# A change to a kernel

A Trainium2 kernel in raw Bass. Each change is traced through the code before it is run; then its result is given, and at the end why.

## The inputs

The reference program's inputs, by name, type and shape:

~~~text
x: float32 [3125, 256]
src: int32 [53125]
dst: int32 [53125]
L0_gnn_w: float32 [1]
L0_gnn_W1: float32 [64, 256]
L0_gnn_W2: float32 [32, 64]
L0_gnn_W3: float32 [256, 32]
L0_mix_Wq: float32 [256, 256]
L0_mix_Wkv: float32 [512, 256]
L0_mix_Wproj: float32 [256, 256]
L0_mix_bproj: float32 [256]
L0_ffn_router_w: float32 [8, 256]
L0_ffn_w1: float32 [8, 256, 256]
L0_ffn_b1: float32 [8, 256]
L0_ffn_w2: float32 [8, 256, 256]
L0_ffn_b2: float32 [8, 256]
~~~

## The kernel

This version passes the check below. Parts that the changes do not touch are left out, as marked.

~~~python
from contextlib import ExitStack
import concourse.bass as bass
import concourse.mybir as mybir
from concourse.alu_op_type import AluOpType as ALU
F32, F16, BF16 = mybir.dt.float32, mybir.dt.float16, mybir.dt.bfloat16
I32, U32 = mybir.dt.int32, mybir.dt.uint32
ACT = mybir.ActivationFunctionType
AX_X = mybir.AxisListType.X
N, D = 3125, 256
NE = 53125
TP = 125
NT = N // TP
J = 5
G = NT // J
EC = NE // TP
P = 128
BT = 18
ST = NT * BT
H1, H2 = 64, 32
NX = 8
HD = 32
EPS = 1e-5
PU = 5
BATCHES = EC // PU
OB = 4
HALF = (EC + 1) // 2
MAGIC = 12582912.0
CA, CB = 3 * TP, 2 * TP
SPAN = [(0, CA), (CA, CA + CB)]
NOWHERE = 600.0
SPILL_BANKS = [(0, 7), (7, 13), (13, 19), (19, 25)]
assert EC % PU == 0 and BATCHES % OB == 1 and NT % 2 == 1 and ST <= 512
def build(nc, a, out):
    ztab = nc.dram_tensor("ztab", (N, 3 * H1), BF16, kind="Internal").ap()
    with ExitStack() as ctx:
        def sb(name, shape, dt=F32):
            return ctx.enter_context(nc.sbuf_tensor(name, shape, dt))
        def sem(name):
            return ctx.enter_context(nc.semaphore(name))
        bank = [ctx.enter_context(nc.psum_tensor(f"bank{i}", [P, 512], F32)) for i in range(8)]
        m0, m1, h0, h1, y0, y1, agg_ps, lg_ps = bank
        yslot = [b[0:TP, 0:D] for b in (y0, y1)]
        hbank = (m0, m1, h0)
        c0, c1 = h1, lg_ps
        by_token = [c0[0:TP, 0:D], c0[0:TP, D:2 * D], c1[0:TP, 0:D], c1[0:TP, D:2 * D], c0[0:TP, 0:D]]
        xb = sb("xb", [TP, NT, D])
        z = sb("z", [TP, NT, H1])
        class Region:
            def __init__(self, name, words):
                self.t, self.at, self.words = sb(name, [P, words]), 0, words
            def restart(self):
                self.at = 0
                return self
            def take(self, rows, n, dt=F32):
                words = n if dt in (F32, I32) else (n + 1) // 2
                v = self.t[0:rows, self.at:self.at + words]
                self.at += words
                assert self.at <= self.words
                return v if dt == F32 else v.bitcast(dt)[:, 0:n]
        r = Region("region_xn", NT * D)
        xnT_all = r.take(P, NT * 2 * TP)
        r.restart()
        tT = r.take(P, 2 * J * TP).rearrange("p (k n) -> p k n", k=2)
        hT = r.take(P, 4 * J * TP).rearrange("p (s f n) -> p s f n", s=2, f=2)
        h1T = r.take(H1, J * TP)
        h2T = r.take(H2, J * TP)
        combT = r.take(NX, J * TP)
        r = Region("region_buckets", NT * EC + 1)
        flat_boh = r.take(TP, NT * EC, F16)
        flat_cnt = r.take(TP, NT * EC, F16)
        boh = flat_boh.rearrange("p (b c) -> p b c", b=NT)
        cnt = flat_cnt.rearrange("p (b c) -> p b c", b=NT)
        r.restart()
        moh = r.take(TP, OB * PU * ST, F16).rearrange("p (b u n) -> p b u n", b=OB, u=PU)
        eqh = r.take(TP, OB * P * PU, F16).rearrange("p (b n u) -> p b n u", b=OB, u=PU)
        soh1 = r.take(TP, OB * P * PU, F16).rearrange("p (b u n) -> p b u n", b=OB, u=PU)
        soh2 = r.take(TP, OB * P * PU, F16).rearrange("p (b n u) -> p b n u", b=OB, u=PU)
        r.restart()
        x2 = r.take(TP, J * D).rearrange("p (j d) -> p j d", j=J)
        tk = r.take(TP, J * D).rearrange("p (j d) -> p j d", j=J)
        acc = r.take(TP, J * D).rearrange("p (j d) -> p j d", j=J)
        mctx = r.take(P, 2 * P).rearrange("p (c n) -> p c n", c=2)
        eq = r.take(P, 4 * TP).rearrange("p (s n) -> p s n", s=2)
        qp = r.take(P, 4 * TP).rearrange("p (s n) -> p s n", s=2)
        den = r.take(P, 4 * TP).rearrange("p (s n) -> p s n", s=2)
        qn = r.take(P, 4 * TP).rearrange("p (s n) -> p s n", s=2)
        hs = r.take(TP, J * H1).rearrange("p (j h) -> p j h", j=J)
        noh = r.take(P, 2 * TP * BT, BF16).rearrange("p (s n c) -> p s n c", s=2, c=BT)
        r = Region("region_rows", J * BT * 3 * H1 // 2)
        prod = r.take(TP, NT * HALF).rearrange("p (b c) -> p b c", b=NT)
        xn = r.take(TP, 2 * D).rearrange("p (s d) -> p s d", s=2)
        kb = r.take(TP, 2 * D).rearrange("p (s d) -> p s d", s=2)
        vb = r.take(TP, 2 * D).rearrange("p (s d) -> p s d", s=2)
        ek = r.take(TP, 2 * D).rearrange("p (s d) -> p s d", s=2)
        r.restart()
        spill_rows = r.take(TP, 3 * H1, BF16).rearrange("p (s h) -> p s h", s=3)
        spill_rhs = r.take(TP, 3 * NT * H1, BF16).rearrange("p (s b h) -> p s b h", s=3, b=NT)
        spill_oh = r.take(TP, TP, BF16)
        spill_in = r.take(TP, NT, BF16)
        spill_dst = r.take(TP, 1, I32)
        r.restart()
        rows = r.take(P, J * BT * 3 * H1, BF16).rearrange("p (r s h) -> p r s h", r=J * BT, s=3)
        r = Region("region_w1", NX * 2 * D)
        zparts = r.take(TP, NT * 3 * H1, BF16).rearrange("p (t s h) -> p t s h", t=NT, s=3)
        zrest = r.take(TP, NT * H1).rearrange("p (t h) -> p t h", t=NT)
        r.restart()
        w1 = r.take(P, NX * 2 * D).rearrange("p (e k f) -> p e k f", e=NX, k=2)
        r = Region("region_w2", NX * 2 * D)
        src = r.take(TP, EC, I32)
        dst = r.take(TP, EC, I32)
        rnd = r.take(TP, EC)
        tile_of = r.take(TP, EC, F16)
        local = r.take(TP, EC)
        val1 = r.take(TP, EC)
# ... lines 115 to 117 left out
        place_row = r.take(TP, EC, F16)
        spilled = r.take(TP, EC)
        place_col = odd
        spill_tile = pos
        r.restart()
        w2 = r.take(P, NX * 2 * D).rearrange("p (e k f) -> p e k f", e=NX, k=2)
        xnT = sb("xnT", [P, 2, 2, TP])
        wq = sb("wq", [P, 2, D])
        wkv = sb("wkv", [P, 2, 2 * D])
        wp = sb("wp", [P, 2, D])
        w1g = sb("w1g", [P, 2, H1])
        w2g = sb("w2g", [H1, H2])
        w3g = sb("w3g", [H2, D])
        rw = sb("rw", [P, 2, NX])
        b1 = sb("b1", [P, NX, 2])
        b2 = sb("b2", [NX, D])
        bp = sb("bp", [1, D])
        wself = sb("wself", [TP, 1])
        ident = sb("ident", [P, P])
        before = sb("before", [TP, TP])
        ones = sb("ones", [TP, TP])
        same_head = sb("same_head", [P, P])
        zeros = sb("zeros", [P, 512], BF16)
# ... lines 141 to 171 left out
        ex = sb("ex", [TP, J, NX])
        exs = sb("exs", [TP, J])
        pw = sb("pw", [TP, J, 2])
        pws = sb("pws", [TP, J])
        pick = sb("pick", [TP, 2, J, NX])
        comb = sb("comb", [TP, J, NX])
        edges_in, gnn_in, mix_in, ffn_in, wx_in = map(sem, ("edges_in", "gnn_in", "mix_in", "ffn_in", "wx_in"))
        x_in = [sem(f"x_in{g}") for g in range(G)]
        pool_set, pool_step, dve_step, act_step = map(sem, ("pool_set", "pool_step", "dve_step", "act_step"))
        stats_done, std_done, shift_done, xn_done = map(sem, ("stats_done", "std_done", "shift_done", "xn_done"))
        t1_ready, t1_copied, z_ready, z_copied = map(sem, ("t1_ready", "t1_copied", "z_ready", "z_copied"))
        zpart0_done, zrest_done, zpart1_done, zparts_done, ztab_stored = map(sem, (
            "zpart0_done", "zrest_done", "zpart1_done", "zparts_done", "ztab_stored"))
        counts_ready, totals_ready, eqh_ready, moh_ready, oh_ready, oh2_ready, oh_used, placed, slots_done = map(sem, (
            "counts_ready", "totals_ready", "eqh_ready", "moh_ready", "oh_ready", "oh2_ready", "oh_used", "placed", "slots_done"))
        spill_known, spill_landed, spill_ready, spill_summed, spill_total, spill_added, values_free = map(sem, (
            "spill_known", "spill_landed", "spill_ready", "spill_summed", "spill_total", "spill_added",
            "values_free"))
        spill_step, stats2_done = map(sem, ("spill_step", "stats2_done"))
        xnT_kept, xn_added, kv_ready, kv_read, ek_done, k_done, ctx_used = map(sem, (
            "xnT_kept", "xn_added", "kv_ready", "kv_read", "ek_done", "k_done", "ctx_used"))
        ctx_ready, ctx_masked, mout_ready, mout_done = map(sem, (
            "ctx_ready", "ctx_masked", "mout_ready", "mout_done"))
        q_ready, eq_done, qp_done, den_ready, den_read, den_inv, qn_done, mix_ready, mix_added = map(sem, (
            "q_ready", "eq_done", "qp_done", "den_ready", "den_read", "den_inv", "qn_done", "mix_ready",
            "mix_added"))
        landed = [sem(f"landed{j}") for j in range(J)]
        noh_ready, bucket_used = map(sem, ("noh_ready", "bucket_used"))
        hs_done, g1_ready, g1_done, g2_ready, g2_done, g3_ready, x2_done = map(sem, (
            "hs_done", "g1_ready", "g1_done", "g2_ready", "g2_done", "g3_ready", "x2_done"))
        var2_done, std2_done, tk_done, t3_ready, tT_done = map(sem, (
            "var2_done", "std2_done", "tk_done", "t3_ready", "tT_done"))
        lg_ready, top_done, ex_done, comb_done, ct_ready, ct_done, b2_ready, acc_set = map(sem, (
            "lg_ready", "top_done", "ex_done", "comb_done", "ct_ready", "ct_done", "b2_ready", "acc_set"))
        h_ready, h_done, y_ready, y_read, stored = map(sem, ("h_ready", "h_done", "y_ready", "y_read", "stored"))
        dst_copied = sem("dst_copied")
        passed = sem("passed")
        def tile(x, t):
            return x[:, bass.ds(t, 1), :].rearrange("p a d -> p (a d)")
        def columns(v, n, w):
            return v[:, bass.ds(n * PU, PU)].rearrange("p (a u) -> p a u", a=1).to_broadcast([TP, w, PU])
        block = ctx.enter_context(nc.Block())
        @block.sync
        def _(sp):
            sp.sem_inc(stored, 16)
            sp.dma_start(src, a["src"].rearrange("(p c) -> p c", p=TP)).then_inc(edges_in, 16)
            sp.dma_start(dst, a["dst"].rearrange("(p c) -> p c", p=TP)).then_inc(edges_in, 16)
            for g in range(G):
                sp.dma_start(xb[:, g * J:(g + 1) * J, :],
                             a["x"].rearrange("(g t p) d -> g p t d", p=TP, g=G)[g]).then_inc(x_in[g], 16)
            sp.dma_start(w1g[:], a["W1T"].rearrange("(k p) h -> p k h", p=P)).then_inc(gnn_in, 16)
            sp.dma_start(wself[:], a["w"].rearrange("(a b) -> a b", a=1).to_broadcast([TP, 1])).then_inc(gnn_in, 16)
            sp.dma_start(w2g[:], a["W2T"]).then_inc(gnn_in, 16)
            sp.dma_start(w3g[:], a["W3T"]).then_inc(gnn_in, 16)
            sp.dma_start(wkv[:], a["WkvT"].rearrange("(k p) h -> p k h", p=P)).then_inc(mix_in, 16)
            sp.dma_start(wq[:], a["WqT"].rearrange("(k p) h -> p k h", p=P)).then_inc(mix_in, 16)
            sp.dma_start(wp[:], a["WpT"].rearrange("(k p) h -> p k h", p=P)).then_inc(mix_in, 16)
            sp.dma_start(bp[:], a["bp"].rearrange("(a d) -> a d", a=1)).then_inc(mix_in, 16)
            sp.dma_start(rw[:], a["rT"].rearrange("(k p) h -> p k h", p=P)).then_inc(ffn_in, 16)
            sp.dma_start(b1[:], a["b1T"].rearrange("p (e k) -> p e k", e=NX)).then_inc(ffn_in, 16)
            sp.dma_start(b2[:], a["b2"]).then_inc(ffn_in, 16)
            sp.wait_ge(zparts_done, 1)
            sp.dma_start(ztab.rearrange("(t p) h -> p t h", p=TP),
                         zparts.rearrange("p t s h -> p t (s h)")).then_inc(ztab_stored, 16)
            sp.wait_ge(ztab_stored, 16)
            sp.dma_start(w1, a["w1"].rearrange("e (k p) f -> p e k f", p=P)).then_inc(wx_in, 16)
            sp.wait_ge(values_free, 1)
            sp.dma_start(w2, a["w2"].rearrange("e (k p) f -> p e k f", p=P)).then_inc(wx_in, 16)
            with sp.Fori(0, G) as i:
                sp.wait_ge(y_read, (i + 1) * NX * J + 2)
                sp.dma_start(out.rearrange("(g j p) d -> g p j d", p=TP, j=J)[bass.ds(i, 1), :, :, :]
                             .rearrange("g p j d -> p (g j) d"), acc).then_inc(stored, 16)
                sp.wait_ge(stored, (i + 2) * 16)
                sp.sem_inc(passed, 1)
        @block.gpsimd
        def _(pool):
            nc.gpsimd.memset(ident[:], 0.0).then_inc(pool_step, 1)
            nc.gpsimd.memset(before[:], 1.0).then_inc(pool_step, 1)
            nc.gpsimd.memset(same_head[:], 1.0).then_inc(pool_step, 1)
# ... lines 251 to 276 left out
            def attention_in(t, s):
                pool.wait_ge(xn_done, t + 1)
                pool.sem_inc(passed, 1)
                nc.gpsimd.tensor_tensor(tile(xb, t), tile(xb, t), xn[:, s, :], ALU.add).then_inc(xn_added, 1)
                pool.wait_ge(t1_copied, t + 3)
                nc.gpsimd.tensor_copy(xnT_all[:, bass.ds(t * (2 * TP), 2 * TP)],
                                      xnT[:, s, :, :].rearrange("p k n -> p (k n)")).then_inc(xnT_kept, 1)
                pool.wait_ge(ek_done, t + 1)
                nc.gpsimd.tensor_tensor(kb[:, s, :], kb[:, s, :], ek[:, s, :], ALU.add).then_inc(k_done, 1)
# ... lines 286 to 289 left out
            def second_value(n, b):
                pool.wait_ge(eqh_ready, n + 1)
                pool.sem_inc(passed, 1)
                nc.gpsimd.tensor_tensor(soh2[:, b, :, :], eqh[:, b, :, :], columns(val2, n, P), ALU.mult
                                        ).then_inc(oh2_ready, 1)
# ... lines 295 to 326 left out
        def _(act):
# ... lines 328 to 331 left out
            def normalize(t, s):
                act.wait_ge(xn_added, t + 1)
                nc.scalar.activation(xn[:, s, :], tile(xb, t), ACT.Identity, scale=rstd[:, bass.ds(t, 1)],
                                     bias=shift[:, bass.ds(t, 1)]).then_inc(xn_done, 1)
            def copy_transposed(t, s):
                act.wait_ge(t1_ready, t + 1)
                act.wait_ge(kv_ready, t + 1)
                act.wait_ge(xnT_kept, t + 1)
                nc.scalar.copy(xnT[:, s, :, :], (m0, m1)[s][:, 0:CB].rearrange("p (k n) -> p k n", k=2)
                               ).then_inc(t1_copied, 1)
            def copy_z(t, s):
                act.wait_ge(z_ready, t + 1)
                nc.scalar.copy(tile(z, t), (h0, h1)[s][0:TP, 0:H1]).then_inc(z_copied, 1)
            def k_and_v(t, s):
                kv = (y0, y1)[s]
# ... lines 347 to 349 left out
                nc.scalar.activation(kb[:, s, :], kv[0:TP, 0:D], ACT.Relu)
                nc.scalar.copy(vb[:, s, :], kv[0:TP, D:2 * D]).then_inc(kv_read, 1)
                act.wait_ge(act_step, t + 1)
                nc.scalar.activation(ek[:, s, :], ek[:, s, :], ACT.Exp, scale=-1.0).then_inc(ek_done, 1)
# ... lines 354 to 359 left out
            def step(t, s):
                copy_transposed(t + 1, 1 - s)
                normalize(t + 2, s)
                copy_z(t, s)
                k_and_v(t, s)
# ... lines 365 to 373 left out
            act.wait_ge(z_copied, NT + 2)
            nc.scalar.copy(zparts[:, :, 0, :], z[:]).then_inc(zpart0_done, 1)
            def first_value(n, b):
                act.wait_ge(eqh_ready, n + 1)
                for u in range(PU):
                    last = nc.scalar.activation(soh1[:, b, u, :], eqh[:, b, :, u], ACT.Copy,
                                                scale=val1[:, bass.ds(n * PU + u, 1)])
                last.then_inc(oh_ready, 1)
            with act.Fori(0, BATCHES // OB // 2) as i:
                for b in range(OB):
                    first_value(i * OB + b, b)
            act.wait_ge(zrest_done, 1)
            nc.scalar.copy(zparts[:, :, 1, :], zrest).then_inc(zpart1_done, 1)
            with act.Fori(BATCHES // OB // 2, BATCHES // OB) as i:
                for b in range(OB):
                    first_value(i * OB + b, b)
            first_value(BATCHES - 1, 0)
            for c in range(2):
                act.wait_ge(mout_ready, c + 1)
                nc.scalar.copy(mout[:, c, :], (m0, m1)[c][:, 0:D]).then_inc(mout_done, 1)
            def q_half(t, s):
                act.wait_ge(q_ready, t + 1)
                act.wait_ge(qp_done, t + 1)
                nc.scalar.activation(eq[:, s, :], (m0, m1)[s][:, 0:CB], ACT.Relu, scale=-1.0).then_inc(act_step, 1)
                act.wait_ge(act_step, t + (NT + 1))
                nc.scalar.activation(eq[:, s, :], eq[:, s, :], ACT.Exp, scale=-1.0).then_inc(eq_done, 1)
            with act.Fori(0, NT // 2) as i:
                for s in range(2):
                    q_half(i * 2 + s, s)
            q_half(NT - 1, 0)
            def relu_g1(g):
                act.wait_ge(g1_ready, g + 1)
                nc.scalar.activation(h1T[:, 0:CA], c0[0:H1, 0:CA], ACT.Relu)
                nc.scalar.activation(h1T[:, CA:CA + CB], c1[0:H1, 0:CB], ACT.Relu).then_inc(g1_done, 1)
            def relu_g2(g):
                act.wait_ge(g2_ready, g + 1)
                nc.scalar.activation(h2T[:, 0:CA], c0[0:H2, 0:CA], ACT.Relu)
                nc.scalar.activation(h2T[:, CA:CA + CB], c1[0:H2, 0:CB], ACT.Relu).then_inc(g2_done, 1)
            def token_scale(g):
                act.wait_ge(var2_done, g + 1)
                nc.scalar.activation(std2[:], mv2[:, :, 1], ACT.Sqrt, bias=epsc[:]).then_inc(std2_done, 1)
            def copy_tokens(g):
                for k, (pa, pb) in enumerate(((c0, c1), (y0, y1))):
                    act.wait_ge(t3_ready, g * 2 + (k + 1))
                    nc.scalar.copy(tT[:, k, 0:CA], pa[:, 0:CA])
                    last = nc.scalar.copy(tT[:, k, CA:CA + CB], pb[:, 0:CB])
                last.then_inc(tT_done, 1)
            relu_g1(0)
            relu_g2(0)
            token_scale(0)
            copy_tokens(0)
            def group(i, following):
                def gelu(e):
                    act.wait_ge(y_ready, i * (NX * J) + max(e, 1) * J)
                    for f in range(2):
                        for v, (lo, hi) in enumerate(SPAN):
                            n = 4 * e + 2 * f + v
                            act.wait_ge(h_ready, i * (4 * NX) + (n + 1))
                            nc.scalar.activation(hT[:, e % 2, f, lo:hi], hbank[n % 3][:, 0:hi - lo], ACT.Gelu,
                                                 bias=b1[:, e, f:f + 1]).then_inc(h_done, 1)
                act.wait_ge(top_done, i + 1)
                nc.scalar.activation(ex[:], ex[:], ACT.Exp).then_inc(ex_done, 1)
                gelu(0)
                gelu(1)
                act.wait_ge(ct_ready, i + 1)
                nc.scalar.copy(combT[:, 0:CA], c0[0:NX, 0:CA])
                nc.scalar.copy(combT[:, CA:CA + CB], c1[0:NX, 0:CB]).then_inc(ct_done, 1)
                for e in range(2, NX):
                    gelu(e)
                    if following is not None and e == 6:
                        relu_g1(following)
                        relu_g2(following)
                if following is not None:
                    token_scale(following)
                    copy_tokens(following)
            with act.Fori(0, G - 1) as i:
# ... lines 450 to 452 left out
        def _(dve):
            step = [0]
            def link(ins):
                step[0] += 1
                ins.then_inc(dve_step, 1)
                dve.wait_ge(dve_step, step[0])
            dve.wait_ge(edges_in, 32)
            link(nc.vector.tensor_scalar(rnd, src, 1.0 / TP, 0.5 / TP - 0.5, ALU.mult, ALU.add))
            link(nc.vector.tensor_scalar(tile_of, rnd, MAGIC, -MAGIC, ALU.add, ALU.add))
# ... lines 462 to 485 left out
            nc.vector.tensor_tensor(edges_of[:, 1:NT], end[:, 1:NT], end[:, 0:NT - 1],
                                    ALU.subtract).then_inc(counts_ready, 1)
            dve.wait_ge(totals_ready, 1)
            above, total = agg_ps[0:TP, 0:NT], agg_ps[0:TP, NT:2 * NT]
# ... lines 490 to 522 left out
            dve.wait_ge(zpart0_done, 1)
            nc.vector.tensor_tensor(zrest, z[:], zparts[:, :, 0, :], ALU.subtract).then_inc(zrest_done, 1)
            with dve.Fori(5, 12) as i:
                for b in range(OB):
                    place(i * OB + b, b)
            dve.wait_ge(gnn_in, 64)
            nc.vector.tensor_scalar(z[:], z[:], wself[:, 0:1], None, ALU.mult)
            dve.wait_ge(zpart1_done, 1)
            nc.vector.tensor_tensor(zparts[:, :, 2, :], zrest, zparts[:, :, 1, :],
                                    ALU.subtract).then_inc(zparts_done, 1)
            with dve.Fori(12, BATCHES // OB) as i:
                for b in range(OB):
                    place(i * OB + b, b)
            place(BATCHES - 1, 0)
            dve.wait_ge(placed, 1)
            got1, got2 = h0[:, 0:ST], h1[:, 0:ST]
            link(nc.vector.tensor_scalar(slot_odd[:], got2, float(P), None, ALU.is_ge))
# ... lines 540 to 542 left out
            with dve.If(dve.value_load(spill[0:1, 0:1], min_val=0, max_val=1) > 0):
# ... lines 544 to 557 left out
                for (b0, b1_), ps in zip(SPILL_BANKS, (m0, m1, y0, y1)):
                    last = nc.vector.tensor_tensor(
                        z[:, b0:b1_, :], z[:, b0:b1_, :],
                        ps[0:TP, 0:(b1_ - b0) * H1].rearrange("p (b h) -> p b h", h=H1), ALU.add)
                last.then_inc(spill_added, 1)
                dve.wait_ge(spill_added, 1)
            dve.sem_inc(values_free, 1)
            dve.wait_ge(ctx_ready, 1)
            for c in range(2):
                nc.vector.tensor_tensor(mctx[:, c, :], lg_ps[:, c * P:(c + 1) * P], same_head[:], ALU.mult)
            link(nc.vector.tensor_copy(ksum[:], lg_ps[:, 2 * P:2 * P + 2]))
            for c in range(2):
                last = nc.vector.tensor_scalar(ksb[:, c, :], same_head[:], ksum[:, c:c + 1], None, ALU.mult)
            last.then_inc(ctx_masked, 1)
            def q_whole(t, s):
                dve.wait_ge(eq_done, t + 1)
                dve.wait_ge(qn_done, t + 1)
                nc.vector.scalar_tensor_tensor(qp[:, s, :], (m0, m1)[s][:, 0:CB], 0.0, eq[:, s, :],
                                               ALU.max, ALU.add).then_inc(qp_done, 1)
            def divide(t, s):
                dve.wait_ge(den_ready, t + 3)
                dve.wait_ge(mix_ready, t + 1)
                nc.vector.tensor_scalar(den[:, s, :], (h0, h1)[s][:, 0:CB], 1e-6, None, ALU.max).then_inc(den_read, 1)
                dve.wait_ge(den_read, t + 3)
                nc.vector.reciprocal(den[:, s, :], den[:, s, :]).then_inc(den_inv, 1)
                dve.wait_ge(den_inv, t + 1)
                nc.vector.tensor_tensor(qn[:, s, :], den[:, s, :], qp[:, s, :], ALU.mult).then_inc(qn_done, 1)
            def mix_add(t, s):
                dve.wait_ge(mix_ready, t + 3)
                nc.vector.tensor_tensor(tile(xb, t), tile(xb, t), yslot[s], ALU.add).then_inc(mix_added, 1)
            def q_step(t, s):
                q_whole(t + 1, 1 - s)
                divide(t, s)
                mix_add(t - 1, 1 - s)
# ... lines 592 to 606 left out
            def node_onehots(g, j):
                dve.wait_ge(bucket_used, g * J + J + max(j - 1, 0))
                dve.sem_inc(passed, 1)
                sources = slot_src[:, bass.ds(g * (J * BT) + j * BT, BT)]
                nc.vector.tensor_tensor(noh[:, j % 2, :, :], iota_node[:],
                                        sources.rearrange("p (a c) -> p a c", a=1).to_broadcast([P, TP, BT]),
                                        ALU.is_equal).then_inc(noh_ready, 1)
# ... lines 614 to 618 left out
            def chain(ins):
                count[0] += 1
                ins.then_inc(dve_step, 1)
                dve.wait_ge(dve_step, count[1] * CHAIN + (link0 + count[0]))
            def add_self(g):
                dve.wait_ge(bucket_used, g * J + 2 * J)
                dve.sem_inc(passed, 1)
                nc.vector.tensor_tensor(hs, z[:, bass.ds(g * J, J), :],
                                        agg_ps[0:TP, 0:J * H1].rearrange("p (j h) -> p j h", j=J),
                                        ALU.add).then_inc(hs_done, 1)
            def add_graph(g, tiles):
                for j in tiles:
                    dve.wait_ge(g3_ready, g * J + (2, 2, 4, 4, 5)[j])
                    nc.vector.scalar_tensor_tensor(x2[:, j, :], by_token[j], 0.0, tile(xb, g * J + j),
                                                   ALU.max, ALU.add).then_inc(x2_done, 1)
                for j in tiles:
                    dve.wait_ge(x2_done, g * J + (j + 1))
                    last = nc.vector.bn_stats(stats2[:, j, :], x2[:, j, :]).then_inc(stats2_done, 1)
            def variance(g):
                dve.wait_ge(stats2_done, g * J + J)
                dve.sem_inc(passed, 1)
                for j in range(J):
                    last = nc.vector.bn_aggr(mv2[:, j, :], stats2[:, j, :])
                last.then_inc(var2_done, 1)
            def normalize_tokens(g):
                dve.wait_ge(std2_done, g + 1)
                chain(nc.vector.reciprocal(rstd2[:], std2[:]))
                chain(nc.vector.scalar_tensor_tensor(shift2[:], mv2[:, :, 0], -1.0, rstd2[:], ALU.mult, ALU.mult))
                for j in range(J):
                    last = nc.vector.tensor_scalar(tk[:, j, :], x2[:, j, :], rstd2[:, j:j + 1], shift2[:, j:j + 1],
                                                   ALU.mult, ALU.add)
                last.then_inc(tk_done, 1)
            add_self(0)
            add_graph(0, range(J))
            variance(0)
            normalize_tokens(0)
            link0, count[0] = link0 + count[0], 0
            dve.sem_inc(y_read, 2)
            def group(i, following):
                count[:] = [0, i]
                dve.wait_ge(y_read, i * (NX * J) + 2)
                dve.wait_ge(lg_ready, i + 1)
                chain(nc.vector.tensor_copy(lg[:].rearrange("p j x -> p (j x)"), c0[0:TP, 0:J * NX]))
                dve.sem_inc(passed, 1)
                for j in range(J):
                    last = nc.vector.max(top[:, j, :], lg[:, j, :])
                chain(last)
                dve.sem_inc(passed, 1)
                for j in range(J):
                    nc.vector.max_index(top_at[:, j, :], top[:, j, :], lg[:, j, :])
                nc.vector.tensor_tensor(ex[:], top[:], top[:, :, 0:1].to_broadcast([TP, J, NX]),
                                        ALU.subtract).then_inc(top_done, 1)
                dve.wait_ge(top_done, i + 1)
                chain(nc.vector.tensor_copy(top_atf[:], top_at[:]))
# ... lines 673 to 693 left out
                dve.wait_ge(stored, i * 16 + 16)
                dve.wait_ge(tk_done, i + 1)
                chain(nc.vector.tensor_tensor(acc, x2, tk, ALU.add))
                for j in range(J):
# ... lines 698 to 700 left out
                def add_expert(e, tiles):
                    for j in tiles:
                        q = e * J + j
                        dve.wait_ge(y_ready, i * (NX * J) + (q + J + 1))
                        if e > 0:
                            dve.wait_ge(y_read, i * (NX * J) + (q - J + 3))
                        nc.vector.scalar_tensor_tensor(acc[:, j, :], yslot[q % 2], comb[:, j, e:e + 1], acc[:, j, :],
                                                       ALU.mult, ALU.add).then_inc(y_read, 1)
                if following is None:
                    for e in range(NX):
# ... lines 711 to 714 left out
                for e in range(NX - 1):
                    add_expert(e, range(J))
                    if e + 2 < J:
                        node_onehots(following, e + 2)
                    if e == 4:
                        add_self(following)
                    if e == 5:
                        add_graph(following, range(4))
                add_graph(following, [4])
                variance(following)
                add_expert(NX - 1, range(2))
                normalize_tokens(following)
                add_expert(NX - 1, range(2, J))
                assert count[0] == CHAIN, count[0]
            with dve.Fori(0, G - 1) as i:
                group(i, i + 1)
            group(G - 1, None)
        @block.tensor
        def _(pe):
            def zero(ps, start):
                w = ps.shape[-1]
                return nc.tensor.matmul(ps, zeros[:, 0:ps.shape[0]], zeros[:, 0:w], start=start, stop=not start,
                                        skip_group_check=True)
            pe.sem_inc(oh_used, OB)
# ... lines 739 to 747 left out
            def transpose(t, s):
                pe.wait_ge(xn_done, t + 1)
                pe.wait_ge(t1_copied, t + 1)
                for k in range(2):
                    last = nc.tensor.transpose((m0, m1)[s][:, k * TP:(k + 1) * TP],
                                               xn[:, s, k * P:(k + 1) * P], ident[0:TP, 0:TP])
                last.then_inc(t1_ready, 1)
# ... lines 755 to 775 left out
            def step(t, s):
                transpose(t + 1, 1 - s)
                z_k_v(t, s)
                context(t - 1, 1 - s)
            transpose(0, 0)
            transpose(1, 1)
            pe.wait_ge(gnn_in, 64)
            pe.wait_ge(mix_in, 64)
            z_k_v(0, 0)
            with pe.Fori(0, 2) as i:
# ... lines 786 to 817 left out
            zero(got[0], False)
            zero(got[1], False).then_inc(placed, 1)
            pe.wait_ge(kv_read, NT + 2)
            pe.wait_ge(spill_known, 1)
# ... lines 822 to 843 left out
            def queries(t, s):
                pe.wait_ge(qp_done, t + 1)
                for c in range(2):
                    for k in range(2):
                        last = nc.tensor.matmul((m0, m1)[s][:, c * TP:(c + 1) * TP], wq[:, k, c * P:(c + 1) * P],
                                                xnT_all[:, bass.ds(t * (2 * TP) + k * TP, TP)],
                                                start=(k == 0), stop=(k == 1))
                last.then_inc(q_ready, 1)
            def denominators(t, s):
                pe.wait_ge(qp_done, t + 3)
                pe.wait_ge(den_read, t + 1)
                for c in range(2):
                    last = nc.tensor.matmul((h0, h1)[s][:, c * TP:(c + 1) * TP], ksb[:, c, :],
                                            qp[:, s, c * TP:(c + 1) * TP], start=True, stop=True)
                last.then_inc(den_ready, 1)
            def attend(t, s):
                pe.wait_ge(qn_done, t + 3)
                pe.wait_ge(mix_added, t + 1)
                nc.tensor.matmul(yslot[s], ones[0:1, 0:TP], bp[:], start=True, stop=False)
                for c in range(2):
                    last = nc.tensor.matmul(yslot[s], qn[:, s, c * TP:(c + 1) * TP], mout[:, c, :],
                                            start=False, stop=(c == 1))
                last.then_inc(mix_ready, 1)
            def q_step(t, s):
                queries(t + 2, s)
                denominators(t + 1, 1 - s)
                attend(t, s)
# ... lines 871 to 891 left out
            def graph1(g):
                pe.wait_ge(hs_done, g + 1)
                pe.sem_inc(passed, 1)
                for j in range(J):
                    ps = c0[0:H1, j * TP:(j + 1) * TP] if j < 3 else c1[0:H1, (j - 3) * TP:(j - 2) * TP]
                    last = nc.tensor.transpose(ps, hs[:, j, :], ident[0:TP, 0:TP])
                last.then_inc(g1_ready, 1)
            def graph2(g):
                pe.wait_ge(g1_done, g + 1)
                pe.sem_inc(passed, 1)
                for (lo, hi), ps in zip(SPAN, (c0, c1)):
                    last = nc.tensor.matmul(ps[0:H2, 0:hi - lo], w2g[:], h1T[:, lo:hi], start=True, stop=True)
                last.then_inc(g2_ready, 1)
            def graph3(g, tiles):
                pe.wait_ge(g2_done, g + 1)
                for j in tiles:
                    if j == 4:
                        pe.wait_ge(x2_done, g * J + 2)
                    nc.tensor.matmul(by_token[j], h2T[:, j * TP:(j + 1) * TP], w3g[:],
                                     start=True, stop=True).then_inc(g3_ready, 1)
            def transpose_tokens(g):
                pe.wait_ge(tk_done, g + 1)
                for k, (pa, pb) in enumerate(((c0, c1), (y0, y1))):
                    if k == 1:
                        pe.wait_ge(y_read, g * (NX * J) + 2)
                    for j in range(J):
                        ps = pa[:, j * TP:(j + 1) * TP] if j < 3 else pb[:, (j - 3) * TP:(j - 2) * TP]
                        last = nc.tensor.transpose(ps, tk[:, j, k * P:(k + 1) * P], ident[0:TP, 0:TP])
                    last.then_inc(t3_ready, 1)
            pe.wait_ge(mix_added, NT + 2)
            graph1(0)
            graph2(0)
            graph3(0, range(J))
            transpose_tokens(0)
            pe.wait_ge(wx_in, 32)
            pe.wait_ge(ffn_in, 48)
            pe.sem_inc(h_done, 3)
            pe.sem_inc(y_ready, J)
            def group(i, following):
                pe.wait_ge(tT_done, i + 1)
                for j in range(J):
                    for k in range(2):
                        last = nc.tensor.matmul(c0[0:TP, j * NX:(j + 1) * NX], tT[:, k, j * TP:(j + 1) * TP],
                                                rw[:, k, :], start=(k == 0), stop=(k == 1))
                last.then_inc(lg_ready, 1)
                def first_layer(e):
                    for f in range(2):
                        for v, (lo, hi) in enumerate(SPAN):
                            n = 4 * e + 2 * f + v
                            pe.wait_ge(h_done, i * (4 * NX) + max(n + 1, 3))
                            for k in range(2):
                                last = nc.tensor.matmul(hbank[n % 3][:, 0:hi - lo], w1[:, e, k, f * P:(f + 1) * P],
                                                        tT[:, k, lo:hi], start=(k == 0), stop=(k == 1))
                            last.then_inc(h_ready, 1)
                def second_layer(e):
                    pe.wait_ge(h_done, i * (4 * NX) + (4 * e + 7))
                    for j in range(J):
                        q = e * J + j
                        pe.wait_ge(y_read, i * (NX * J) + (q + 1))
                        for f in range(2):
                            last = nc.tensor.matmul(yslot[q % 2], hT[:, e % 2, f, j * TP:(j + 1) * TP],
                                                    w2[:, e, f, :], start=(f == 0), stop=(f == 1))
                        last.then_inc(y_ready, 1)
                first_layer(0)
                first_layer(1)
                pe.wait_ge(comb_done, i + 1)
                for j in range(J):
                    ps = c0[0:NX, j * TP:(j + 1) * TP] if j < 3 else c1[0:NX, (j - 3) * TP:(j - 2) * TP]
                    last = nc.tensor.transpose(ps, comb[:, j, :], ident[0:TP, 0:TP])
                last.then_inc(ct_ready, 1)
                pe.wait_ge(ct_done, i + 1)
                for j in range(J):
                    if j == 4:
                        pe.wait_ge(acc_set, i * J + 2)
                    nc.tensor.matmul(by_token[j], combT[:, j * TP:(j + 1) * TP], b2[:],
                                     start=True, stop=True).then_inc(b2_ready, 1)
                for e in range(NX):
                    if 1 <= e < NX - 1:
                        first_layer(e + 1)
                    if following is None:
                        second_layer(e)
                        continue
                    if e < J:
                        sum_bucket(following, e)
                    if e == 5:
                        graph1(following)
                    if e == 6:
                        graph3(following, range(4))
                    second_layer(e)
                    if e == 5:
                        graph2(following)
                    if e == 6:
                        graph3(following, [4])
                if following is not None:
                    transpose_tokens(following)
# ... lines 987 to 989 left out
CHAIN = 15
def kernel(**inputs):
# ... lines 992 to 1005 left out
    a = {k: nc.dram_tensor(f"in_{k}", v.shape, mybir.dt.from_np(v.dtype), kind="ExternalInput").ap()
         for k, v in arrays.items()}
    out = nc.dram_tensor("out", (N, D), F32, kind="ExternalOutput").ap()
# ... lines 1009 to 1012 left out
~~~

## The check

Each version is built for the chip and then run in the instruction-level simulator with its race detector on. The run must end, and the outputs must be finite and agree with the reference within bounds. A version can fail by a data race, a semaphore race, a deadlock, NaN or inf, wrong values, a read of memory that it has not written, or a refusal by the build. The simulator fills memory that was never written with NaN and refuses most reads of bytes that still belong to an earlier tile.

## Change 1, to the kernel above

~~~diff
--- before.py
+++ after.py
@@ -3,6 +3,7 @@
 import concourse.mybir as mybir
 from concourse.alu_op_type import AluOpType as ALU
 F32, F16, BF16 = mybir.dt.float32, mybir.dt.float16, mybir.dt.bfloat16
+F32R = mybir.dt.float32r
 I32, U32 = mybir.dt.int32, mybir.dt.uint32
 ACT = mybir.ActivationFunctionType
 AX_X = mybir.AxisListType.X
@@ -27,6 +28,9 @@
 MAGIC = 12582912.0
 CA, CB = 3 * TP, 2 * TP
 SPAN = [(0, CA), (CA, CA + CB)]
+WR = J * TP + 1
+SPAN_R = [(0, 314), (314, WR)]
+NEW = 4
 NOWHERE = 600.0
 SPILL_BANKS = [(0, 7), (7, 13), (13, 19), (19, 25)]
 assert EC % PU == 0 and BATCHES % OB == 1 and NT % 2 == 1 and ST <= 512
@@ -47,10 +51,16 @@
         z = sb("z", [TP, NT, H1])
         class Region:
             def __init__(self, name, words):
-                self.t, self.at, self.words = sb(name, [P, words]), 0, words
+                with nc.sbuf_tensor(name, [P, words], F32) as first:
+                    self.t, self.at, self.words = first, 0, words
+                self.rounded = sb(name + "_r", [P, words], F32R)
             def restart(self):
                 self.at = 0
                 return self
+            def take_rounded(self, rows, n):
+                self.at += n
+                assert self.at <= self.words
+                return self.rounded[0:rows, self.at - n:self.at]
             def take(self, rows, n, dt=F32):
                 words = n if dt in (F32, I32) else (n + 1) // 2
                 v = self.t[0:rows, self.at:self.at + words]
@@ -60,11 +70,13 @@
         r = Region("region_xn", NT * D)
         xnT_all = r.take(P, NT * 2 * TP)
         r.restart()
-        tT = r.take(P, 2 * J * TP).rearrange("p (k n) -> p k n", k=2)
+        t_hi = r.take_rounded(P, 2 * WR).rearrange("p (k n) -> p k n", k=2)
+        t_lo = r.take_rounded(P, 2 * WR).rearrange("p (k n) -> p k n", k=2)
         hT = r.take(P, 4 * J * TP).rearrange("p (s f n) -> p s f n", s=2, f=2)
         h1T = r.take(H1, J * TP)
         h2T = r.take(H2, J * TP)
-        combT = r.take(NX, J * TP)
+        combT = h1T[0:NX, :]
+        lgT = h2T[0:NX, :]
         r = Region("region_buckets", NT * EC + 1)
         flat_boh = r.take(TP, NT * EC, F16)
         flat_cnt = r.take(TP, NT * EC, F16)
@@ -79,12 +91,14 @@
         x2 = r.take(TP, J * D).rearrange("p (j d) -> p j d", j=J)
         tk = r.take(TP, J * D).rearrange("p (j d) -> p j d", j=J)
         acc = r.take(TP, J * D).rearrange("p (j d) -> p j d", j=J)
-        mctx = r.take(P, 2 * P).rearrange("p (c n) -> p c n", c=2)
         eq = r.take(P, 4 * TP).rearrange("p (s n) -> p s n", s=2)
         qp = r.take(P, 4 * TP).rearrange("p (s n) -> p s n", s=2)
-        den = r.take(P, 4 * TP).rearrange("p (s n) -> p s n", s=2)
+        den = r.take(P, 4 * TP)
+        mctx = den[:, 0:2 * P].rearrange("p (c n) -> p c n", c=2)
+        den = den.rearrange("p (s n) -> p s n", s=2)
         qn = r.take(P, 4 * TP).rearrange("p (s n) -> p s n", s=2)
         hs = r.take(TP, J * H1).rearrange("p (j h) -> p j h", j=J)
+        w1_hi_b = r.take_rounded(P, (NX - NEW) * 2 * D).rearrange("p (e k f) -> p e k f", e=NX - NEW, k=2)
         noh = r.take(P, 2 * TP * BT, BF16).rearrange("p (s n c) -> p s n c", s=2, c=BT)
         r = Region("region_rows", J * BT * 3 * H1 // 2)
         prod = r.take(TP, NT * HALF).rearrange("p (b c) -> p b c", b=NT)
@@ -105,6 +119,8 @@
         zrest = r.take(TP, NT * H1).rearrange("p (t h) -> p t h", t=NT)
         r.restart()
         w1 = r.take(P, NX * 2 * D).rearrange("p (e k f) -> p e k f", e=NX, k=2)
+        r.restart()
+        w1_lo = r.take_rounded(P, NX * 2 * D).rearrange("p (e k f) -> p e k f", e=NX, k=2)
         r = Region("region_w2", NX * 2 * D)
         src = r.take(TP, EC, I32)
         dst = r.take(TP, EC, I32)
@@ -121,6 +137,9 @@
         spill_tile = pos
         r.restart()
         w2 = r.take(P, NX * 2 * D).rearrange("p (e k f) -> p e k f", e=NX, k=2)
+        w1_hi_a = sb("w1_hi_a", [P, NEW, 2, D], F32R)
+        rw_hi = sb("rw_hi", [P, 2, NX], F32R)
+        rw_lo = sb("rw_lo", [P, 2, NX], F32R)
         xnT = sb("xnT", [P, 2, 2, TP])
         wq = sb("wq", [P, 2, D])
         wkv = sb("wkv", [P, 2, 2 * D])
@@ -188,6 +207,8 @@
             "spill_known", "spill_landed", "spill_ready", "spill_summed", "spill_total", "spill_added",
             "values_free"))
         spill_step, stats2_done = map(sem, ("spill_step", "stats2_done"))
+        w1_in, w1_hi_done, w1_lo_done, t_hi_done, t_lo_done, lgT_ready, lgT_done, pad_set = map(sem, (
+            "w1_in", "w1_hi_done", "w1_lo_done", "t_hi_done", "t_lo_done", "lgT_ready", "lgT_done", "pad_set"))
         xnT_kept, xn_added, kv_ready, kv_read, ek_done, k_done, ctx_used = map(sem, (
             "xnT_kept", "xn_added", "kv_ready", "kv_read", "ek_done", "k_done", "ctx_used"))
         ctx_ready, ctx_masked, mout_ready, mout_done = map(sem, (
@@ -199,8 +220,8 @@
         noh_ready, bucket_used = map(sem, ("noh_ready", "bucket_used"))
         hs_done, g1_ready, g1_done, g2_ready, g2_done, g3_ready, x2_done = map(sem, (
             "hs_done", "g1_ready", "g1_done", "g2_ready", "g2_done", "g3_ready", "x2_done"))
-        var2_done, std2_done, tk_done, t3_ready, tT_done = map(sem, (
-            "var2_done", "std2_done", "tk_done", "t3_ready", "tT_done"))
+        var2_done, std2_done, tk_done, t3_ready = map(sem, (
+            "var2_done", "std2_done", "tk_done", "t3_ready"))
         lg_ready, top_done, ex_done, comb_done, ct_ready, ct_done, b2_ready, acc_set = map(sem, (
             "lg_ready", "top_done", "ex_done", "comb_done", "ct_ready", "ct_done", "b2_ready", "acc_set"))
         h_ready, h_done, y_ready, y_read, stored = map(sem, ("h_ready", "h_done", "y_ready", "y_read", "stored"))
@@ -210,6 +231,8 @@
             return x[:, bass.ds(t, 1), :].rearrange("p a d -> p (a d)")
         def columns(v, n, w):
             return v[:, bass.ds(n * PU, PU)].rearrange("p (a u) -> p a u", a=1).to_broadcast([TP, w, PU])
+        def w1_hi(e):
+            return w1_hi_a[:, e, :, :] if e < NEW else w1_hi_b[:, e - NEW, :, :]
         block = ctx.enter_context(nc.Block())
         @block.sync
         def _(sp):
@@ -234,7 +257,7 @@
             sp.dma_start(ztab.rearrange("(t p) h -> p t h", p=TP),
                          zparts.rearrange("p t s h -> p t (s h)")).then_inc(ztab_stored, 16)
             sp.wait_ge(ztab_stored, 16)
-            sp.dma_start(w1, a["w1"].rearrange("e (k p) f -> p e k f", p=P)).then_inc(wx_in, 16)
+            sp.dma_start(w1, a["w1"].rearrange("e (k p) f -> p e k f", p=P)).then_inc(w1_in, 16)
             sp.wait_ge(values_free, 1)
             sp.dma_start(w2, a["w2"].rearrange("e (k p) f -> p e k f", p=P)).then_inc(wx_in, 16)
             with sp.Fori(0, G) as i:
@@ -388,6 +411,12 @@
                 for b in range(OB):
                     first_value(i * OB + b, b)
             first_value(BATCHES - 1, 0)
+            act.wait_ge(w1_in, 16)
+            act.wait_ge(ffn_in, 48)
+            act.wait_ge(placed, 1)
+            nc.scalar.copy(rw_hi[:], rw[:]).then_inc(w1_hi_done, 1)
+            for e in range(NX):
+                nc.scalar.copy(w1_hi(e), w1[:, e, :, :]).then_inc(w1_hi_done, 1)
             for c in range(2):
                 act.wait_ge(mout_ready, c + 1)
                 nc.scalar.copy(mout[:, c, :], (m0, m1)[c][:, 0:D]).then_inc(mout_done, 1)
@@ -415,25 +444,30 @@
             def copy_tokens(g):
                 for k, (pa, pb) in enumerate(((c0, c1), (y0, y1))):
                     act.wait_ge(t3_ready, g * 2 + (k + 1))
-                    nc.scalar.copy(tT[:, k, 0:CA], pa[:, 0:CA])
-                    last = nc.scalar.copy(tT[:, k, CA:CA + CB], pb[:, 0:CB])
-                last.then_inc(tT_done, 1)
+                    for (lo, hi), ps in zip(SPAN, (pa, pb)):
+                        nc.scalar.copy(t_hi[:, k, lo:hi], ps[:, 0:hi - lo]).then_inc(t_hi_done, 1)
             relu_g1(0)
             relu_g2(0)
             token_scale(0)
             copy_tokens(0)
             def group(i, following):
-                def gelu(e):
+                def gelu(e, halves=range(2)):
                     act.wait_ge(y_ready, i * (NX * J) + max(e, 1) * J)
-                    for f in range(2):
-                        for v, (lo, hi) in enumerate(SPAN):
-                            n = 4 * e + 2 * f + v
+                    for f in halves:
+                        for v, (lo, hi) in enumerate(SPAN_R):
+                            n, hi = 4 * e + 2 * f + v, min(hi, J * TP)
                             act.wait_ge(h_ready, i * (4 * NX) + (n + 1))
                             nc.scalar.activation(hT[:, e % 2, f, lo:hi], hbank[n % 3][:, 0:hi - lo], ACT.Gelu,
                                                  bias=b1[:, e, f:f + 1]).then_inc(h_done, 1)
+                act.wait_ge(lgT_ready, i + 1)
+                for (lo, hi), ps in zip(SPAN_R, (c0, c1)):
+                    hi = min(hi, J * TP)
+                    last = nc.scalar.copy(lgT[:, lo:hi], ps[0:NX, 0:hi - lo])
+                last.then_inc(lgT_done, 1)
+                gelu(0, [0])
                 act.wait_ge(top_done, i + 1)
                 nc.scalar.activation(ex[:], ex[:], ACT.Exp).then_inc(ex_done, 1)
-                gelu(0)
+                gelu(0, [1])
                 gelu(1)
                 act.wait_ge(ct_ready, i + 1)
                 nc.scalar.copy(combT[:, 0:CA], c0[0:NX, 0:CA])
@@ -569,6 +603,13 @@
             for c in range(2):
                 last = nc.vector.tensor_scalar(ksb[:, c, :], same_head[:], ksum[:, c:c + 1], None, ALU.mult)
             last.then_inc(ctx_masked, 1)
+            dve.wait_ge(w1_hi_done, NX + 1)
+            dve.wait_ge(w1_in, 16)
+            dve.wait_ge(ffn_in, 48)
+            nc.vector.tensor_tensor(rw_lo[:], rw[:], rw_hi[:].bitcast(F32), ALU.subtract)
+            for e in range(NX):
+                last = nc.vector.tensor_tensor(w1_lo[:, e, :, :], w1[:, e, :, :], w1_hi(e).bitcast(F32), ALU.subtract)
+            last.then_inc(w1_lo_done, 1)
             def q_whole(t, s):
                 dve.wait_ge(eq_done, t + 1)
                 dve.wait_ge(qn_done, t + 1)
@@ -648,12 +689,23 @@
                     last = nc.vector.tensor_scalar(tk[:, j, :], x2[:, j, :], rstd2[:, j:j + 1], shift2[:, j:j + 1],
                                                    ALU.mult, ALU.add)
                 last.then_inc(tk_done, 1)
+            def low_tokens(g):
+                for k, (pa, pb) in enumerate(((c0, c1), (y0, y1))):
+                    for v, ((lo, hi), ps) in enumerate(zip(SPAN, (pa, pb))):
+                        dve.wait_ge(t_hi_done, g * 4 + (k * 2 + v + 1))
+                        last = nc.vector.tensor_tensor(t_lo[:, k, lo:hi], ps[:, 0:hi - lo],
+                                                       t_hi[:, k, lo:hi].bitcast(F32), ALU.subtract)
+                last.then_inc(t_lo_done, 1)
+            dve.sem_inc(y_read, 2)
             add_self(0)
+            nc.vector.tensor_copy(t_hi[:, :, WR - 1:WR], zeros[:, 0:2].rearrange("p (k a) -> p k a", a=1))
+            nc.vector.tensor_copy(t_lo[:, :, WR - 1:WR], zeros[:, 0:2].rearrange("p (k a) -> p k a", a=1)
+                                  ).then_inc(pad_set, 1)
             add_graph(0, range(J))
             variance(0)
             normalize_tokens(0)
+            low_tokens(0)
             link0, count[0] = link0 + count[0], 0
-            dve.sem_inc(y_read, 2)
             def group(i, following):
                 count[:] = [0, i]
                 dve.wait_ge(y_read, i * (NX * J) + 2)
@@ -725,6 +777,7 @@
                 add_expert(NX - 1, range(2))
                 normalize_tokens(following)
                 add_expert(NX - 1, range(2, J))
+                low_tokens(following)
                 assert count[0] == CHAIN, count[0]
             with dve.Fori(0, G - 1) as i:
                 group(i, i + 1)
@@ -925,24 +978,28 @@
             transpose_tokens(0)
             pe.wait_ge(wx_in, 32)
             pe.wait_ge(ffn_in, 48)
+            pe.wait_ge(w1_lo_done, 1)
+            pe.wait_ge(pad_set, 1)
             pe.sem_inc(h_done, 3)
             pe.sem_inc(y_ready, J)
             def group(i, following):
-                pe.wait_ge(tT_done, i + 1)
-                for j in range(J):
-                    for k in range(2):
-                        last = nc.tensor.matmul(c0[0:TP, j * NX:(j + 1) * NX], tT[:, k, j * TP:(j + 1) * TP],
-                                                rw[:, k, :], start=(k == 0), stop=(k == 1))
-                last.then_inc(lg_ready, 1)
-                def first_layer(e):
-                    for f in range(2):
-                        for v, (lo, hi) in enumerate(SPAN):
+                def product(ps, hi_lo, lo, hi):
+                    steps = [(k, w, t) for k in range(2) for w, t in ((0, t_hi), (0, t_lo), (1, t_hi))]
+                    for n, (k, w, t) in enumerate(steps):
+                        last = nc.tensor.matmul(ps, hi_lo[w][:, k, :], t[:, k, lo:hi],
+                                                start=(n == 0), stop=(n == len(steps) - 1))
+                    return last
+                pe.wait_ge(t_lo_done, i + 1)
+                for (lo, hi), ps in zip(SPAN_R, (c0, c1)):
+                    last = product(ps[0:NX, 0:hi - lo], (rw_hi[:], rw_lo[:]), lo, hi)
+                last.then_inc(lgT_ready, 1)
+                def first_layer(e, halves=range(2)):
+                    for f in halves:
+                        parts = [w[:, :, f * P:(f + 1) * P] for w in (w1_hi(e), w1_lo[:, e, :, :])]
+                        for v, (lo, hi) in enumerate(SPAN_R):
                             n = 4 * e + 2 * f + v
                             pe.wait_ge(h_done, i * (4 * NX) + max(n + 1, 3))
-                            for k in range(2):
-                                last = nc.tensor.matmul(hbank[n % 3][:, 0:hi - lo], w1[:, e, k, f * P:(f + 1) * P],
-                                                        tT[:, k, lo:hi], start=(k == 0), stop=(k == 1))
-                            last.then_inc(h_ready, 1)
+                            product(hbank[n % 3][:, 0:hi - lo], parts, lo, hi).then_inc(h_ready, 1)
                 def second_layer(e):
                     pe.wait_ge(h_done, i * (4 * NX) + (4 * e + 7))
                     for j in range(J):
@@ -952,7 +1009,14 @@
                             last = nc.tensor.matmul(yslot[q % 2], hT[:, e % 2, f, j * TP:(j + 1) * TP],
                                                     w2[:, e, f, :], start=(f == 0), stop=(f == 1))
                         last.then_inc(y_ready, 1)
-                first_layer(0)
+                first_layer(0, [0])
+                pe.wait_ge(lgT_done, i + 1)
+                pe.sem_inc(passed, 1)
+                for j in range(J):
+                    last = nc.tensor.transpose(c0[0:TP, j * NX:(j + 1) * NX], lgT[:, j * TP:(j + 1) * TP],
+                                               ident[0:NX, 0:NX])
+                last.then_inc(lg_ready, 1)
+                first_layer(0, [1])
                 first_layer(1)
                 pe.wait_ge(comb_done, i + 1)
                 for j in range(J):
~~~

### Trace

1. The diff in order.
 - Constants: `F32R`, `WR = J*TP+1 = 626`, `SPAN_R = [(0,314),(314,626)]`, `NEW = 4`.
 - `Region`: opens a float32 tensor, closes it, and opens a float32r tensor `name_r`; adds `take_rounded`.
 - region_xn: `tT` becomes `t_hi` and `t_lo`; `combT` aliases `h1T`, `lgT` aliases `h2T`.
 - region_buckets: `mctx` aliases `den`; `w1_hi_b` is added before `noh`.
 - region_w1: `w1_lo` lies over `w1`. New: `w1_hi_a`, `rw_hi`, `rw_lo`.
 - Semaphores: eight new, `tT_done` removed.
 - SP: the `w1` load now increments `w1_in`.
 - ACT: copies into `rw_hi` and `w1_hi`; `copy_tokens` writes `t_hi`; `gelu` takes halves; an `lgT` copy.
 - DVE: subtractions into `rw_lo`, `w1_lo`; `low_tokens`; pad columns; `sem_inc(y_read, 2)` moves earlier.
 - PE: waits on `w1_lo_done`, `pad_set`; `product` of six matmuls; transposed logits.

2. Do the regions fit? region_xn has 25*256 = 6400 words: 1252 + 1252 + 2500 + 625 + 625 = 6254. region_buckets has 25*425+1 = 10626: 3*1280 + 4*500 + 320 = 6160, `w1_hi_b` 4*512 = 2048 to 8208, `noh` 2250 to 10458. region_w1 is filled by `w1_lo` exactly, 4096 words. The internal asserts hold. The new standalone tensor is 8 KiB per partition; the full SBUF total cannot be formed from the print.

3. Does `w1_hi_b` (words 6160 to 8208) overwrite one-hots still in use? `moh` ends at 4500, `eqh` at 5780, `soh1` at 7060, `soh2` at 8340, so it overlaps the last two. ACT does `act.wait_ge(placed, 1)` first, and PE increments `placed` on its last placing matmul. The Trainium skill's TensorE page states that matmuls finish in program order, so the reads are over. `noh` at 8208 follows DVE's own wait on `placed`.

4. Can `mctx` in `den` be overwritten early? `divide(0,0)` writes `den` after `den_ready >= 3`. The seed is on a left-out line; the matching `den_read` pattern (t+1 on PE, t+3 on DVE) fits a seed of 2, so 3 needs the first real denominator matmul. `mout` uses banks m0 and m1, which `queries` reuses; the exact place of those matmuls is left out. The printed ACT order puts the `mout` copies before `q_half`, which fits reads of `mctx` before the denominators. Nothing printed contradicts the alias.

5. Is the in-place split of `w1` ordered? ACT reads `w1` after `w1_in >= 16` and increments `w1_hi_done` once for `rw_hi` and eight times in the loop, 9 in all. DVE waits `NX + 1` = 9, then writes `w1_lo[:, e]` over `w1[:, e]` element for element. ACT's reads are finished. DVE increments `ctx_masked` before this wait, so PE's context work does not depend on it; ACT's copies wait only on `placed`, `ffn_in` and `w1_in`. No cycle there.

6. Who feeds each wait on the weight loads? Before the change:
 `sp.dma_start(w1, ...).then_inc(wx_in, 16)` and `sp.dma_start(w2, ...).then_inc(wx_in, 16)`, together 32, and PE holds `pe.wait_ge(wx_in, 32)` before the first group. After the change the first is `.then_inc(w1_in, 16)`; only the `w2` load remains on `wx_in`. It stands outside the `Fori`, so it runs once. The maximum of `wx_in` is therefore 16.

7. Was PE's constant changed too? The PE hunk shows `pe.wait_ge(wx_in, 32)` as an unchanged context line, followed by `pe.wait_ge(ffn_in, 48)` and the added `pe.wait_ge(w1_lo_done, 1)`. Could a left-out line add the missing 16? The old printed sum was already exactly 32, one full load of each weight, and no hunk adds an increment. On the printed lines the wait cannot be met: PE stops after `transpose_tokens(0)`.

8. What follows from the stop, run forward? PE never reaches `pe.sem_inc(h_done, 3)` or `group`. ACT finishes `copy_tokens(0)` with `t_hi_done` at 4, then waits `lgT_ready >= 1`, which comes only from PE's `product`. DVE finishes `low_tokens(0)`, passes `y_read >= 2`, then waits `lg_ready >= 1`, also PE's. SP waits `y_read >= 1*40 + 2 = 42` with the value at 2. All four stand still, and no output row is stored.

9. Could something fail before that point? The pad columns of `t_hi`, `t_lo` are words 625, 1251, 1877 and 2503, over `xnT_all`. DVE writes them after `q_whole` of the last tile, which waited on `eq_done`, hence on `q_ready` of all tiles; the queries are done reading.
 `low_tokens(0)`: for k=0, v=0 DVE reads c0 after `t_hi_done >= 1`, while ACT may read c1, a different bank; y0 and y1 need 3 and 4. PE rewrites c0 only after `t_lo_done`. The bank rule of the PSUM page is kept.

10. Does the moved `sem_inc(y_read, 2)` matter? `transpose_tokens(0)` waits `y_read >= 2` before writing y0 and y1. With the increment before `add_self(0)` PE can pass, and `mix_added >= NT + 2` already frees those banks. With the increment at its old place, `low_tokens(0)` would have waited in a circle, so the move closes that one.

11. Operands: `rw_hi`, `rw_lo`, `w1_hi`, `w1_lo` are written as float32r by copies or subtractions, and so are `t_hi`, `t_lo`, pads included. Widths 314 and 312 fit one bank of 512 fp32. Both operands of `product` share the dtype. The Trainium skill does not state a further float32r width rule; the widths are even anyway.

12. In-group aliases, briefly: `combT` over `h1T` is rewritten by `relu_g1(following)` after PE's later `g1_ready`; `lgT` over `h2T` is written after `lgT_ready`, later on PE than `graph3`. `first_layer(0,[0])` needs `h_done` 3, which is seeded. The logits' c0 transposes follow `lgT_done`. None is reached in the run, though.

13. Weighing: the one certain fault is `wx_in`, which reaches 16 while PE waits for 32, on every schedule. Steps 2 to 5 and 9 to 11 leave no earlier failure on the printed lines; the unprinted SBUF total and the `mctx` matmuls' place are the small remaining doubts. The forecast is that the run stops with PE waiting at `pe.wait_ge(wx_in, 32)` and the other engines behind it: a deadlock.

Verdict before the run: it deadlocks (chance of passing: 3 in 100).

### Result

The version deadlocked.

~~~text
DeadlockException: Deadlock detected!
simulate(): machine quiescent with 8 timeline(s) still parked — deadlock:
  The program has branches, so an instruction said to be still to come may never run.
  Core 0: PE is stuck at I-3885 (EventSemaphore, just after kernel.py:972): wx_in (Sem104) is 16 and must be >= 32. Everything found on this core that adds to it has run; SP I-76 (DMACopy, kernel.py:262) is the last in program order.
  Core 0: PL is stuck at I-5183 (FusedRegOps, just before kernel.py:339): bucket_used (Sem179) is 10 and must be >= 11. PE I-4065 (Matmult, kernel.py:940) would add 1, but comes 144 instructions after I-3885, where PE is stuck; 4 more instructions would add to it.
  Core 0: DVE is stuck at I-2517 (TensorCopy, kernel.py:713): lg_ready (Sem191) is 0 and must be >= 1. PE I-3932 (Matmult, kernel.py:1016) would add 1, but comes 36 instructions after I-3885, where PE is stuck; 1 more instruction would add to it.
  Core 0: SP is stuck at I-5167 (FusedRegOps, just before kernel.py:265): y_read (Sem202) is 2 and must be >= 42. DVE I-2638 (TensorScalarPtr, kernel.py:759) would add 1, but comes 61 instructions after I-2517, where DVE is stuck; 79 more instructions would add to it.
  Core 0: ACT is stuck at I-1195 (TensorCopy, kernel.py:465): lgT_ready (Sem150) is 0 and must be >= 1. PE I-3907 (Matmult, kernel.py:989) would add 1, but comes 17 instructions after I-3885, where PE is stuck; 1 more instruction would add to it
~~~

## Trying a fix

Steps 6 and 7 already found this fault: the `w1` load now adds its 16 to `w1_in`, so `wx_in` is 16 where PE must see 32. The repair must ask for the `w2` load alone; `w1_lo_done` already covers `w1`, and no other printed wait on `wx_in` needs mending.

~~~diff
--- before.py
+++ after.py
@@ -977,5 +977,5 @@
             graph3(0, range(J))
             transpose_tokens(0)
-            pe.wait_ge(wx_in, 32)
+            pe.wait_ge(wx_in, 16)
             pe.wait_ge(ffn_in, 48)
             pe.wait_ge(w1_lo_done, 1)
~~~

The single `w2` load brings `wx_in` to exactly 16, its full completion count, so `w2` has landed when PE passes. PE no longer reads `w1` itself; `w1_lo_done` follows both the load and the split. No increment or space is added. The remaining risk is a fault in the group code that the first run never reached: the float32r products, the transposed logits, or the `combT` and `lgT` aliases. Their printed waits appear ordered, so a pass is likely. Chance of passing: 90 in 100.

The patched version passed the check.

The run confirms the one-line patch for the checker; the patched version was not run on a chip. It cures the fault: 16 is the count that the `w2` load alone brings, and the wait still stands before PE's first read of `w2`. It gives up no overlap and no part of the change, and the printed lines show no other place to mend. Group code hidden by the first stop ran clean here.

## Why change 1 failed

The rule is that a wait for at least a count can end only if the increments that can run before it ends bring its semaphore to at least that count. It comes from the code and the message. Before the change, both weight loads added 16 to `wx_in`, so the wait for 32 covered `w1` and `w2` together. A chip would hang too (not run): the Trainium skill's page on hangs names an unsatisfiable semaphore wait as a cause.

The trace in hindsight. The forecast was right; steps 6 and 7 decided it. The recounted totals hold: 6254 of 6400 words, 10458 of 10626, `w1_hi_done` 9, `t_hi_done` 4.

Step 8 is right about the four engines it names but leaves out one: the message also names PL, so five engines are stuck. Step 2 counts one new standalone tensor; `rw_hi` and `rw_lo` are two more, of 64 bytes per partition each.

Step 4 rested on left-out lines (the `den_ready` seed and the `mout` matmuls). Step 3 took the increment of `placed` from the printed `zero(got[1], False)`, which holds. The patched version's pass settles the SBUF total, the `mctx` alias and the float32r operands for the checker only.

To carry over. When a change moves a DMA's increment to a new semaphore, sum what still adds to the old one and compare it with every wait that remains on it, unchanged context lines included.
